# Layer-norm statistics moved to the Vector engine's batch-norm instructions, with the input loads, root passes and transposed-copy step reordered to match

A Trainium2 kernel in raw Bass, reviewed for correctness before it was run.

## The reference

~~~python
import numpy as np
import jax
import jax.numpy as jnp
def _softmax(x, axis=-1):
    return jax.nn.softmax(x, axis=axis)
def _gelu(x):
    return jax.nn.gelu(x, approximate=True)
def _silu(x):
    return jax.nn.silu(x)
def _sigmoid(x):
    return jax.nn.sigmoid(x)
def _layernorm(x, axis=-1, eps=1e-05):
    m = jnp.mean(x, axis=axis, keepdims=True)
    v = jnp.var(x, axis=axis, keepdims=True)
    return (x - m) / jnp.sqrt(v + eps)
def _scatter_add(tgt, idx, src, axis=0):
    return tgt.at[idx].add(src)
def _segment_sum(src, seg, n):
    return jax.ops.segment_sum(src, seg, n)
kernel_name = 'mk_prb_d1_jaxref_r8_ddfff2'
def setup_inputs(seed: int=0):
    np.random.seed(seed)
    _w = jnp.asarray
    def _L0_attn_setup():
        import jax, jax.numpy as jnp
        import numpy as np
        D_MODEL = 128
        N_HEADS = 16
        HEAD_DIM = D_MODEL // N_HEADS
        ROPE_BASE = 10000.0
        def _rope(q, k):
            S, Dh = (q.shape[1], q.shape[-1])
            inv_freq = 1.0 / ROPE_BASE ** (jnp.arange(0, Dh, 2, dtype=jnp.float32) / Dh)
            t = jnp.arange(S, dtype=jnp.float32)
            freqs = jnp.outer(t, inv_freq)
            emb = jnp.concatenate([freqs, freqs], axis=-1)
            cos = jnp.cos(emb)[None, :, None, :]
            sin = jnp.sin(emb)[None, :, None, :]
            def rotate_half(v):
                v1, v2 = (v[..., :Dh // 2], v[..., Dh // 2:])
                return jnp.concatenate([-v2, v1], axis=-1)
            return (q * cos + rotate_half(q) * sin, k * cos + rotate_half(k) * sin)
        key = jax.random.key(seed)
        ks = jax.random.split(key, 5)
        B, S = (1, 512)
        scale = 1.0 / np.sqrt(D_MODEL)
        x = jax.random.normal(ks[0], (B, S, D_MODEL), dtype=jnp.float32)
        Wq = jax.random.normal(ks[1], (D_MODEL, D_MODEL), dtype=jnp.float32) * scale
        Wk = jax.random.normal(ks[2], (D_MODEL, D_MODEL), dtype=jnp.float32) * scale
        Wv = jax.random.normal(ks[3], (D_MODEL, D_MODEL), dtype=jnp.float32) * scale
        Wo = jax.random.normal(ks[4], (D_MODEL, D_MODEL), dtype=jnp.float32) * scale
        return {'x': x, 'Wq': Wq, 'Wk': Wk, 'Wv': Wv, 'Wo': Wo}
    _L0_attn_in = _L0_attn_setup()
    def _L0_ffn_setup():
        import jax, jax.numpy as jnp
        import numpy as np
        B, N, C, F, E, K = (2, 256, 128, 512, 8, 2)
        key = jax.random.key(seed)
        k = jax.random.split(key, 6)
        xavier1 = float(np.sqrt(6.0 / (C + F)))
        xavier2 = float(np.sqrt(6.0 / (F + C)))
        return {'x': jax.random.normal(k[0], (B, N, C), dtype=jnp.float32), 'router_w': jax.random.normal(k[1], (E, C), dtype=jnp.float32) * 0.01, 'w1': jax.random.uniform(k[2], (E, F, C), dtype=jnp.float32, minval=-xavier1, maxval=xavier1), 'b1': jnp.zeros((E, F), dtype=jnp.float32), 'w2': jax.random.uniform(k[3], (E, C, F), dtype=jnp.float32, minval=-xavier2, maxval=xavier2), 'b2': jnp.zeros((E, C), dtype=jnp.float32)}
    _L0_ffn_in = _L0_ffn_setup()
    _d = {'L0_attn_x': _L0_attn_in['x'], 'L0_attn_Wq': _L0_attn_in['Wq'], 'L0_attn_Wk': _L0_attn_in['Wk'], 'L0_attn_Wv': _L0_attn_in['Wv'], 'L0_attn_Wo': _L0_attn_in['Wo'], 'L0_ffn_router_w': _L0_ffn_in['router_w'], 'L0_ffn_w1': _L0_ffn_in['w1'], 'L0_ffn_b1': _L0_ffn_in['b1'], 'L0_ffn_w2': _L0_ffn_in['w2'], 'L0_ffn_b2': _L0_ffn_in['b2']}
    _x0 = _d['L0_attn_x']
    _d['L0_attn_x'] = jax.random.normal(jax.random.fold_in(jax.random.key(seed), 1), (4, 1024, 128), dtype=_x0.dtype)
    del _x0
    return _d
def reference(L0_attn_x, L0_attn_Wq, L0_attn_Wk, L0_attn_Wv, L0_attn_Wo, L0_ffn_router_w, L0_ffn_w1, L0_ffn_b1, L0_ffn_w2, L0_ffn_b2):
    def _L0_attn_ref(x, Wq, Wk, Wv, Wo):
        import jax, jax.numpy as jnp
        import numpy as np
        D_MODEL = 128
        N_HEADS = 16
        HEAD_DIM = D_MODEL // N_HEADS
        ROPE_BASE = 10000.0
        def _rope(q, k):
            S, Dh = (q.shape[1], q.shape[-1])
            inv_freq = 1.0 / ROPE_BASE ** (jnp.arange(0, Dh, 2, dtype=jnp.float32) / Dh)
            t = jnp.arange(S, dtype=jnp.float32)
            freqs = jnp.outer(t, inv_freq)
            emb = jnp.concatenate([freqs, freqs], axis=-1)
            cos = jnp.cos(emb)[None, :, None, :]
            sin = jnp.sin(emb)[None, :, None, :]
            def rotate_half(v):
                v1, v2 = (v[..., :Dh // 2], v[..., Dh // 2:])
                return jnp.concatenate([-v2, v1], axis=-1)
            return (q * cos + rotate_half(q) * sin, k * cos + rotate_half(k) * sin)
        B, S, _ = x.shape
        H, Dh = (N_HEADS, HEAD_DIM)
        q = (x @ Wq.T).reshape(B, S, H, Dh)
        k = (x @ Wk.T).reshape(B, S, H, Dh)
        v = (x @ Wv.T).reshape(B, S, H, Dh)
        q, k = _rope(q, k)
        scale = 1.0 / np.sqrt(Dh)
        scores = jnp.einsum('bqhd,bkhd->bhqk', q, k) * scale
        causal = jnp.triu(jnp.ones((S, S), dtype=bool), k=1)
        scores = jnp.where(causal, -jnp.inf, scores)
        attn = jax.nn.softmax(scores, axis=-1)
        out = jnp.einsum('bhqk,bkhd->bqhd', attn, v).reshape(B, S, H * Dh)
        return out @ Wo.T
    def _L0_ffn_ref(x, router_w, w1, b1, w2, b2):
        import jax, jax.numpy as jnp
        import numpy as np
        B, N, C, F, E, K = (2, 256, 128, 512, 8, 2)
        Bb, Nn, Cc = x.shape
        x_flat = x.reshape(-1, Cc)
        logits = jnp.einsum('tc,ec->te', x_flat, router_w)
        probs = jax.nn.softmax(logits, axis=-1)
        top_w, top_idx = jax.lax.top_k(probs, K)
        top_w = top_w / (jnp.sum(top_w, axis=-1, keepdims=True) + 1e-09)
        h = jnp.einsum('tc,efc->tef', x_flat, w1) + b1[None]
        h = jax.nn.relu(h)
        y = jnp.einsum('tef,ecf->tec', h, w2) + b2[None]
        sel = jnp.take_along_axis(y, top_idx[:, :, None], axis=1)
        out = jnp.einsum('tkc,tk->tc', sel, top_w)
        return out.reshape(Bb, Nn, Cc)
    x = L0_attn_x
    xn = _layernorm(x, axis=-1)
    x = x + _L0_attn_ref(xn, L0_attn_Wq, L0_attn_Wk, L0_attn_Wv, L0_attn_Wo) + _L0_ffn_ref(xn, L0_ffn_router_w, L0_ffn_w1, L0_ffn_b1, L0_ffn_w2, L0_ffn_b2)
    return x
_drawn_inputs = setup_inputs
def setup_inputs(seed=0):
    import zlib
    import numpy as np
    out = dict(_drawn_inputs(seed))
    spreads = {'L0_ffn_b1': (0.0, 0.1), 'L0_ffn_b2': (0.0, 0.1)}
    factors = {}
    for name, (base, spread) in spreads.items():
        noise = np.random.default_rng([zlib.crc32(name.encode()), seed]).standard_normal(out[name].shape)
        drawn = base * np.exp(spread * noise) if base else spread * noise
        out[name] = jnp.asarray(drawn.astype(out[name].dtype))
    for name, factor in factors.items():
        out[name] = (out[name] * factor).astype(out[name].dtype)
    return out
~~~

## The kernel before

This version passed the check below.

Parts that the change does not touch are left out, as marked.

~~~python
from contextlib import ExitStack
import concourse.bass as bass
from concourse import mybir
F32 = mybir.dt.float32
BF16 = mybir.dt.bfloat16
I32 = mybir.dt.int32
ACT = mybir.ActivationFunctionType
ALU = mybir.AluOpType
AX_X = mybir.AxisListType.X
P = 128
B, S, C = 4, 1024, 128
T = S // P
NT = B * T
H, DH = 16, 8
HG = 4
G = H // HG
UNITS = B * G
E, F = 8, 512
FC = F // P
HALF = 512
PARTS = 3
KROWS = PARTS * PARTS * DH
KALL = KROWS + 2
SCALE = DH ** -0.5
BIG = 1e30
EPS = 1e-5
SLOTS = 2 * B * S
ROUND = P
TILES = SLOTS // P + E
WIDE = F + FC + F
LAST = UNITS - G
class Steps:
    def __init__(self, eng, sem, base=0):
        self.eng, self.sem, self.base, self.n = eng, sem, base, 0
    def done(self, ins):
        ins.then_inc(self.sem, 1)
        self.n += 1
    def settle(self):
        self.eng.wait_ge(self.sem, self.base + self.n)
def past(n):
    return not (isinstance(n, int) and n == 0)
def more(u, n):
    return not isinstance(u, int) or u + n < UNITS
def all_units(eng, unit, between_first=None, before_last=None):
    for r in range(G):
        unit(r, r)
# ... lines 47 to 55 left out
def all_tiles(eng, tile):
# ... lines 57 to 61 left out
    for r in range(4):
        tile(TILES - 4 + r, r)
def more_sequences(b):
    return not isinstance(b, int) or b + 1 < B
def max_items():
# ... lines 67 to 90 left out
def block_program(nc, x, w_projs, router, w_experts, b2, rope_t, consts, out,
                  parts_d, heads_d, slots_in_d, slots_out_d, sums_d):
    ctx = ExitStack()
    with ctx:
        def sb(name, shape, dt=F32):
            return ctx.enter_context(nc.sbuf_tensor(name, shape, dt))
        def psum(name, shape):
            return ctx.enter_context(nc.psum_tensor(name, shape, F32))
        def sem(name):
            return ctx.enter_context(nc.semaphore(name))
        ITEMS, STEPS = max_items(), attention_steps()
        NI, NS = len(ITEMS), len(STEPS)
        MI = NI + 1
        early = sb("early", [P, E * WIDE])
        x_all = early[:, 0:NT * C].rearrange("p (t c) -> p t c", c=C)
        tq, tk, qr, kr = (early[:, NT * C + i * S:NT * C + (i + 1) * S] for i in range(4))
        w_all = early[:]
        xn_all = sb("xn_all", [P, NT, C])
        acc = xn_all
        tiles_s = sb("tiles_s", [P, T, C])
        xn = tiles_s[:]
        staged = sb("staged", [P, 2, WIDE])
        sq = staged[:, 0, 0:T * C].rearrange("p (t c) -> p t c", c=C)
        total_x, minus_mean, var, std, rstd = (staged[:, 1, i * NT:(i + 1) * NT] for i in range(5))
        xnT = sb("xnT", [P, S])
        qsplit = sb("qsplit", [P, PARTS, S], BF16)
        ksplit = sb("ksplit", [P, PARTS, S], BF16)
        tabs = sb("tabs", [P, 2, S])
        cos_s, sin_s = tabs[:, 0, :], tabs[:, 1, :]
        b2_blk = tabs[:].rearrange("p a (t c) -> p (a t) c", c=C)
        w_proj = sb("w_proj", [P, 6, C])
        w_router = sb("w_router", [P, E])
        v_all = sb("v_all", [P, UNITS, T, HG * DH])
        logits = sb("logits", [P, NT, E])
        rt = [staged[:, 0, i * NT * E:(i + 1) * NT * E].rearrange(
            "p (t e) -> p t e", e=E) for i in range(4)]
        rt2 = [staged[:, 1, i * NT * E:(i + 1) * NT * E] for i in range(4)]
        below = xnT[:, 0:TILES * E].rearrange("p (j e) -> p j e", e=E)
        ends = xnT[:, TILES * E:TILES * (E + 1)]
        gates = logits
        share = sb("share", [P, 2, NT])
        r_s = sb("r_s", [P, 4, NT])
        r_e = sb("r_e", [P, 4, E])
        r_i = sb("r_i", [P, 2, E], I32)
        slot = sb("slot", [P, 2, NT], I32)
        expert = sb("expert", [P, TILES], I32)
        NCONST = 3 * P + E + NT * E + TILES
        const_s = sb("const_s", [P, NCONST])
        ident = const_s[:, 0:P]
        em8 = const_s[:, 3 * P:3 * P + E]
        inner = const_s[:, 3 * P + E:3 * P + E + NT * E]
        starts = const_s[:, 3 * P + E + NT * E:NCONST]
        ident_b = sb("ident_b", [P, P], BF16)
        mask_b = sb("mask_b", [P, P], BF16)
        before_b = sb("before_b", [P, P], BF16)
        ones_b = sb("ones_b", [P, P], BF16)
        chosen_b = rt2[3].bitcast(BF16)[:, 0:NT * E]
        eps_s = sb("eps_s", [P, 1])
        zeros = sb("zeros", [P, C])
        stacks = [sb(f"stack{i}", [P, 2, HG, S], BF16) for i in range(4)]
        qstk = [t[0:KALL, 0, :, :] for t in stacks]
        kstk = [t[0:KALL, 1, :, :] for t in stacks]
        probs = [sb(f"probs{i}", [P, HG, HALF]) for i in range(3)]
        vst = [sb(f"vst{i}", [P, T, HG, 32]) for i in range(2)]
        oraw = [xnT[:, i * HALF:(i + 1) * HALF] for i in range(2)]
        mx = [sb(f"mx{i}", [P, HG, T]) for i in range(2)]
        mneg = [sb(f"mneg{i}", [P, P], BF16) for i in range(2)]
        mrow = [sb(f"mrow{i}", [2 * HG * T, P], BF16) for i in range(2)]
        gT = ksplit[:].rearrange("p a s -> p (a s)").bitcast(F32)[:, 8 * C:10 * C].rearrange(
            "p (a q) -> p a q", q=P)
        xt = [tiles_s[:, i, :] for i in range(4)]
        xtT = [tiles_s[:, 4 + i, :] for i in range(2)]
        w_s = [staged[:, i, :] for i in range(2)]
        hid = [qsplit[:].rearrange("p a s -> p (a s)").bitcast(F32)[:, i * F:(i + 1) * F] for i in range(2)]
        yst = [ksplit[:].rearrange("p a s -> p (a s)").bitcast(F32)[:, i * C:(i + 1) * C] for i in range(4)]
        got = [ksplit[:].rearrange("p a s -> p (a s)").bitcast(F32)[:, (4 + i) * C:(5 + i) * C] for i in range(4)]
        late = [t[:].rearrange("p a h s -> p (a h s)").bitcast(F32) for t in stacks[0:2]]
        heads_s = [late[b // 2][:, (b % 2) * 2 * S:(b % 2) * 2 * S + S] for b in range(B)]
        over_s = [late[b // 2][:, (b % 2) * 2 * S + S:(b % 2 + 1) * 2 * S] for b in range(B)]
        sums_s = tiles_s[:, 0:B, :]
        bank = ctx.enter_context(nc.psum_tensor("bank", [P, 8, HALF], F32))
        pair = [bank[:, 2 * i:2 * i + 2, :].rearrange("p a b -> p (a b)") for i in range(4)]
        st = [bank[:, i, :] for i in range(3)]
        pv = bank[:, 3, :]
        ms = [pair[2], pair[3]]
        names = """x_loaded w_loaded tab_loaded const_loaded ln_summed ln_mean ln_squared ln_std
        ln_rstd xn_ready xn_kept xnT_made xnT_ready q_made qs_made k_made ks_made v_made logits_made v_copied
        logits_copied roped q_first q_rest k_first k_rest q_split k_split q_used qs_used k_used ks_used
        scratch_written zeros_ready slots_zeroed
        consts_ready pool_step rt_step rt_shifted rt_exped chosen_ready counted gT_made routed scattered
        scores_made scores_read mneg_ready
        diag_seen scoresT_made probs_made diag_masked probs_used heads_copied v_staged
        experts_loaded w1_free w1_staged w2_free w2_staged xT_made xT_ready h_made hid_low hid_high y_made y_copied
        acc_loaded b2_zeroed b2_loaded combined sums_loaded sums_inverted sums_stored
        att_ready proj_made out_stored""".split()
        s = {n: sem(n) for n in names}
        xt_loaded = [sem(f"xt_loaded{i}") for i in range(4)]
        y_stored = [sem(f"y_stored{i}") for i in range(4)]
        gathered = [sem(f"gathered{i}") for i in range(4)]
        late_loaded = [sem(f"late_loaded{i}") for i in range(B)]
        mrow_stored = [sem(f"mrow_stored{i}") for i in range(2)]
# ... lines 192 to 194 left out
        FIRST, TURN = 8, 7
        LEAD = 2
        plan = plan_items(ITEMS, STEPS, FIRST, TURN)
        HALFWAY = (LAST + 1) * MI + sum(ahead == 2 for step in plan for ahead, _ in step)
        def st_of(n):
            return st[n % 3]
        def gather_order(n):
            return n // 4 * 2 + n % 2, n // 2 % 2
        @block.sync
        def _(sp):
            def load_x(b):
                sp.dma_start(x_all[:, b * T:(b + 1) * T, :],
                             x[b * S:(b + 1) * S, :].rearrange("(t p) c -> p t c", p=P)).then_inc(s["x_loaded"], 16)
            load_x(0)
            sp.dma_start(const_s[:], consts).then_inc(s["const_loaded"], 16)
            sp.dma_start(w_proj[:], w_projs).then_inc(s["w_loaded"], 16)
            sp.dma_start(w_router[:], router).then_inc(s["w_loaded"], 16)
            for n in range(2):
                sp.dma_start(tabs[:, n, :], rope_t[n:n + 1, :, :].broadcast_to([H, DH, S])
                             ).then_inc(s["tab_loaded"], 16)
            for b in range(1, B):
                sp.wait_ge(s["x_loaded"], 16 * b)
                load_x(b)
            def keep_sequence(b):
                sp.wait_ge(s["xn_ready"], b + 1)
                sp.dma_start(xn_all[:, bass.ds(b * T, T), :], xn).then_inc(s["xn_kept"], 16)
                for n, (ready, tile) in enumerate(((s["q_split"], qsplit), (s["k_split"], ksplit))):
                    sp.wait_ge(ready, b + 1)
                    for a in range(PARTS):
                        sp.dma_start(parts_d[n, bass.ds(b * G, G), :, a, :, :].rearrange("g h d s -> (g h) d s"),
                                     tile[:, a, :]).then_inc(s["scratch_written"], 16)
            def load_stacks(u, r):
                def rows(n, at, part, count):
                    src = parts_d[n, bass.ds(u, 1), :, part:part + count, :, :].rearrange("o h a d s -> (o a d) h s")
                    sp.dma_start((qstk, kstk)[n][r][at * DH:(at + count) * DH, :, :], src).then_inc(stack_loaded[r], 16)
                for turn in range(PARTS):
# ... lines 231 to 279 left out
            def load_acc():
                sp.wait_ge(s["scattered"], 16 * 2 * NT)
                sp.dma_start(acc[:], x.rearrange("(t p) c -> p t c", p=P)).then_inc(s["acc_loaded"], 16)
            def load_tile(j, r):
                sp.dma_start(xt[r], slots_in_d[bass.ds(j * P, P), :]).then_inc(xt_loaded[r], 16)
            def store_tile(j, r):
                sp.wait_ge(s["y_copied"], j + 1)
                sp.dma_start(slots_out_d[bass.ds(j * P, P), :], yst[r]).then_inc(y_stored[r], 16)
            def tile(j, r):
                if past(j):
# ... lines 290 to 301 left out
            sp.wait_ge(s["consts_ready"], 1)
            sp.wait_ge(s["scratch_written"], 16 * 2 * PARTS)
            for u in range(3):
                load_stacks(u, u)
            with sp.Fori(1, B) as b:
                keep_sequence(b)
            sp.wait_ge(s["zeros_ready"], 1)
            sp.dma_start(slots_in_d.rearrange("(j p) c -> p j c", p=P),
                         zeros[:].unsqueeze(1).broadcast_to([P, TILES, C])).then_inc(s["slots_zeroed"], 16)
            sp.wait_ge(s["scratch_written"], 16 * 2 * PARTS * B)
            store_max_rows(0, 0)
            all_units(sp, unit, before_tiles, experts)
            sp.wait_ge(heads_stored[0], 64 * UNITS)
            sp.wait_ge(heads_stored[1], 64 * UNITS)
            load_sums(B - 1)
            spread_sums(B - 1)
            for b in range(B):
                sp.wait_ge(s["scores_read"], UNITS * MI + b + 1)
                sp.wait_ge(s["combined"], 2 * T * (b + 1))
                sp.dma_start(out[b * S:(b + 1) * S, :].rearrange("(t p) c -> p t c", p=P),
                             acc[:, b * T:(b + 1) * T, :]).then_inc(s["out_stored"], 16)
            sp.wait_ge(s["out_stored"], 16 * B)
        @block.gpsimd
        def _(pool):
            k = Steps(pool, s["pool_step"])
            k.done(pool.memset(eps_s[:], EPS))
            k.settle()
            pool.memset(zeros[:], 0.0).then_inc(s["zeros_ready"], 1)
            pool.wait_ge(s["zeros_ready"], 1)
            def rests(b):
                for first, rest, r, parts, n in (("q_first", "q_rest", qr, qsplit, 1),
                                                 ("k_first", "k_rest", kr, ksplit, 2)):
                    pool.wait_ge(s["roped"], 2 * b + n)
                    pool.wait_ge(s[first], 2 * b + 1)
                    pool.tensor_tensor(r, r, parts[:, 0, :], ALU.subtract).then_inc(s[rest], 1)
            pool.wait_ge(s["const_loaded"], 16)
            k.done(pool.tensor_copy(ident_b[:], ident))
            k.settle()
            k.done(pool.tensor_copy(mask_b[:], const_s[:, P:2 * P]))
            k.settle()
            k.done(pool.tensor_copy(before_b[:], const_s[:, 2 * P:3 * P]))
            k.settle()
            k.done(pool.memset(ones_b[:], 1.0))
            k.settle()
            for i in range(4):
                k.done(pool.memset(kstk[i][64:KALL, :, :], 1.0))
                k.settle()
            for i in range(2):
                k.done(pool.memset(mneg[i][:], 0.0))
                k.settle()
            pool.sem_inc(s["consts_ready"], 1)
# ... lines 353 to 377 left out
            def unit(u, r):
# ... lines 379 to 382 left out
                for n, (c, kb, q0) in enumerate(STEPS):
                    if kb >= 4 * c:
# ... lines 385 to 390 left out
                        d = c * 4 + kb - 4 * c
                        if isinstance(u, int):
                            for n in range(2 * (8 * r + d), 2 * (8 * r + d) + 2):
                                scatter(n) if u < G else gather(n)
            def before_last():
                for r in range(4):
                    pool.wait_ge(y_stored[r], 16 * TILES // 4)
            pool.wait_ge(s["v_copied"], B)
            stage_v(0, 0)
            pool.wait_ge(s["slots_zeroed"], 16)
            pool.wait_ge(s["routed"], 1)
            pool.wait_ge(s["xn_kept"], 16 * B)
            all_units(pool, unit, None, before_last)
        @block.scalar
        def _(act):
            def spread(b):
                act.wait_ge(s["ln_mean"], 1 if isinstance(b, int) and b == 0 else 2)
                if past(b):
                    act.wait_ge(s["ln_squared"], b)
                for t in range(T):
                    col = bass.ds(b * T + t, 1)
                    last = nc.scalar.activation(sq[:, t, :], x_all[:, col, :].rearrange("p o c -> p (o c)"),
                                                ACT.Square, bias=minus_mean[:, col], accum_out=var[:, col])
                last.then_inc(s["ln_squared"], 1)
                act.wait_ge(s["ln_squared"], b + 1)
                cols = bass.ds(b * T, T)
                nc.scalar.activation(std[:, cols], var[:, cols], ACT.Sqrt, bias=eps_s[:], scale=1.0 / C
                                     ).then_inc(s["ln_std"], 1)
            def sequence(b):
                act.wait_ge(s["xnT_made"], b + 1)
                if past(b):
                    act.wait_ge(s["v_made"], b)
                nc.scalar.copy(xnT[:], pair[0]).then_inc(s["xnT_ready"], 1)
                if more_sequences(b):
                    spread(b + 1)
                if past(b):
                    act.wait_ge(s["scratch_written"], 16 * 2 * PARTS * b)
                act.wait_ge(s["roped"], 2 * b + 1)
                nc.scalar.copy(qsplit[:, 0, :], qr).then_inc(s["q_first"], 1)
                act.wait_ge(s["roped"], 2 * b + 2)
                nc.scalar.copy(ksplit[:, 0, :], kr).then_inc(s["k_first"], 1)
                act.wait_ge(s["logits_made"], b + 1)
                nc.scalar.copy(logits[:, bass.ds(b * T, T), :],
                               pair[2][:, 0:T * E].rearrange("p (t e) -> p t e", e=E)).then_inc(s["logits_copied"], 1)
                act.wait_ge(s["v_made"], b + 1)
                nc.scalar.copy(v_all[:, bass.ds(b * G, G), :, :].rearrange("p g t e -> p t g e"),
                               pair[1].rearrange("p (t g e) -> p t g e", t=T, g=G)).then_inc(s["v_copied"], 1)
                act.wait_ge(s["q_rest"], b + 1)
                nc.scalar.copy(qsplit[:, 1, :], qr).then_inc(s["q_first"], 1)
                act.wait_ge(s["k_rest"], b + 1)
                nc.scalar.copy(ksplit[:, 1, :], kr).then_inc(s["k_first"], 1)
            act.wait_ge(s["pool_step"], 1)
            spread(0)
            sequence(0)
            with act.Fori(1, B - 1) as b:
                sequence(b)
            sequence(B - 1)
            act.wait_ge(s["rt_shifted"], 1)
            nc.scalar.activation(rt[1], rt[0], ACT.Exp).then_inc(s["rt_exped"], 1)
            def unit(u, begin=0, end=NS):
                for n in range(begin, end):
                    c, kb, q0 = STEPS[n]
                    if n >= 3 or past(u):
                        act.wait_ge(s["probs_used"], u * NS + n - 2)
                    for h in range(HG):
                        at = n * HG + h
                        act.wait_ge(s["scoresT_made"], u * (NS * HG) + at + 1)
                        nc.scalar.activation(probs[n % 3][:, h, q0:HALF], st_of(at)[:, 0:HALF - q0], ACT.Exp,
                                             scale=SCALE).then_inc(s["probs_made"], 1)
            def tile_T(j, r):
                act.wait_ge(s["xT_made"], j + 1)
                nc.scalar.copy(xtT[r % 2], ms[r % 2][:, 2 * P:3 * P]).then_inc(s["xT_ready"], 1)
            def stage_w1(j, r):
                e = act.value_load(expert[0:1, bass.ds(j, 1)], min_val=0, max_val=E - 1)
                if not isinstance(j, int) or j >= 2:
                    act.wait_ge(s["h_made"], 2 * (j - 1))
                    act.wait_ge(s["hid_low"], 2 * (j - 1))
                    act.wait_ge(s["hid_high"], 2 * (j - 1))
                    act.sem_inc(s["w1_free"], 1)
                nc.scalar.copy(w_s[r % 2][:, 0:F + FC], early[:, bass.ds(e * WIDE, F + FC)]).then_inc(s["w1_staged"], 1)
            def tile(j, r):
                if not isinstance(j, int) or j + 1 < TILES:
# ... lines 473 to 477 left out
                for f in range(FC // 2):
                    nc.scalar.activation(hid[r % 2][:, f * P:(f + 1) * P], ms[r % 2][:, f * P:(f + 1) * P], ACT.Relu,
                                         bias=w_s[r % 2][:, F + f:F + f + 1]).then_inc(s["hid_low"], 1)
                if not isinstance(j, int) or j + 1 < TILES:
                    tile_T(j + 1, r + 1)
            def experts():
# ... lines 484 to 486 left out
                all_tiles(act, tile)
            unit(0)
            with act.Fori(1, LAST) as u:
                unit(u)
            unit(LAST, 0, LEAD)
            experts()
            unit(LAST, LEAD)
            with act.Fori(LAST + 1, UNITS) as u:
                unit(u)
        @block.vector
        def _(dve):
            v = nc.vector
            def row_means(n, begin, end):
                dve.wait_ge(s["x_loaded"], 16 * end)
                cols = slice(begin * T, end * T)
                v.reduce_sum(total_x[:, cols], x_all[:, cols, :], AX_X).then_inc(s["ln_summed"], 1)
                dve.wait_ge(s["ln_summed"], n)
                v.tensor_scalar(minus_mean[:, cols], total_x[:, cols], -1.0 / C, None, ALU.mult
                                ).then_inc(s["ln_mean"], 1)
            def normalise(b):
                dve.wait_ge(s["ln_std"], b + 1)
                cols = bass.ds(b * T, T)
                v.reciprocal(rstd[:, cols], std[:, cols]).then_inc(s["ln_rstd"], 1)
                dve.wait_ge(s["ln_rstd"], b + 1)
                if past(b):
                    dve.wait_ge(s["xnT_made"], b)
                    dve.wait_ge(s["xn_kept"], 16 * b)
                for t in range(T):
                    col = bass.ds(b * T + t, 1)
                    last = v.tensor_scalar(xn[:, t, :],
                                           x_all[:, col, :].rearrange("p o c -> p (o c)"),
                                           minus_mean[:, col], rstd[:, col], ALU.add, ALU.mult)
                last.then_inc(s["xn_ready"], 1)
            def rope(b, made, mades, used, useds, split, ps, pss, t, r):
                dve.wait_ge(s[made], b + 1)
                if past(b):
                    dve.wait_ge(s[split], b)
                v.tensor_tensor(t, ps, cos_s, ALU.mult).then_inc(s[used], 1)
                dve.wait_ge(s[mades], b + 1)
                v.tensor_tensor(r, pss, sin_s, ALU.mult).then_inc(s[useds], 1)
                dve.wait_ge(s[used], b + 1)
                dve.wait_ge(s[useds], b + 1)
                v.tensor_tensor(r, r, t, ALU.add).then_inc(s["roped"], 1)
            def sequence(b):
                rope(b, "q_made", "qs_made", "q_used", "qs_used", "q_split", pair[1], pair[2], tq, qr)
                if more_sequences(b):
                    normalise(b + 1)
                rope(b, "k_made", "ks_made", "k_used", "ks_used", "k_split", pair[3], pair[0], tk, kr)
                for first, rest, split, r, parts in (("q_first", "q_rest", "q_split", qr, qsplit),
                                                     ("k_first", "k_rest", "k_split", kr, ksplit)):
                    dve.wait_ge(s[first], 2 * b + 2)
                    dve.wait_ge(s[rest], b + 1)
                    v.tensor_tensor(parts[:, 2, :], r, parts[:, 1, :], ALU.subtract).then_inc(s[split], 1)
            row_means(1, 0, 1)
            normalise(0)
            row_means(2, 1, B)
            dve.wait_ge(s["tab_loaded"], 16 * 2)
            sequence(0)
            with dve.Fori(1, B - 1) as b:
                sequence(b)
            sequence(B - 1)
            k = Steps(dve, s["rt_step"])
            def wide(t):
                return t.unsqueeze(2).broadcast_to([P, NT, E])
            def step(ins):
                k.done(ins)
                k.settle()
            em = em8.unsqueeze(1).broadcast_to([P, NT, E])
            m0, m1, one1, one2 = rt
            dve.wait_ge(s["logits_copied"], B)
            dve.wait_ge(s["const_loaded"], 16)
            dve.wait_ge(s["xn_ready"], B)
            step(v.reduce_max(r_s[:, 0, :], logits[:], AX_X))
            v.tensor_tensor(m0, logits[:], wide(r_s[:, 0, :]), ALU.subtract).then_inc(s["rt_shifted"], 1)
            dve.wait_ge(s["rt_exped"], 1)
            step(v.reduce_sum(r_s[:, 1, :], m1, AX_X))
            step(v.reciprocal(r_s[:, 0, :], r_s[:, 1, :]))
            step(v.tensor_tensor(m1, m1, wide(r_s[:, 0, :]), ALU.mult))
# ... lines 565 to 579 left out
            step(v.tensor_tensor(m1, one2, wide(share[:, 1, :]), ALU.mult))
            v.tensor_tensor(gates[:], gates[:], m1, ALU.add).then_inc(s["chosen_ready"], 1)
            total, upto, place, _ = rt2
            et = "p (e t) -> p e t"
# ... lines 584 to 602 left out
            for n, one in enumerate((one1, one2)):
                step(v.tensor_tensor(m0, one, place, ALU.mult))
                step(v.reduce_sum(r_s[:, n, :], m0, AX_X))
                step(v.tensor_copy(slot[:, n, :], r_s[:, n, :]))
            dve.wait_ge(s["v_made"], B)
            step(v.tensor_tensor(below, r_e[:, 1, :].unsqueeze(1).broadcast_to([P, TILES, E]),
                                 starts.unsqueeze(2).broadcast_to([P, TILES, E]), ALU.is_le))
            step(v.reduce_sum(ends, below, AX_X))
            step(v.tensor_scalar(expert[:], ends, float(E - 1), None, ALU.min))
            dve.wait_ge(s["gT_made"], 1)
            dve.wait_ge(s["scratch_written"], 16 * 2 * PARTS * B)
            v.tensor_copy(gT.rearrange("p a b -> p (a b)"), bank[:, 1, 0:2 * P]).then_inc(s["routed"], 1)
            dve.wait_ge(s["consts_ready"], 1)
            def read_item(u, r, n):
# ... lines 617 to 620 left out
                src = at[:, 0:w] if len(hs) == 1 else at[:, 0:len(hs) * step].rearrange(
                    "p (h w) -> p h w", w=step)[:, :, 0:w]
                v.reduce_max(mx[r % 2][:, hs[0]:hs[-1] + 1, qb], src, AX_X).then_inc(s["scores_read"], 1)
            def split_max(u, r):
                dve.wait_ge(s["scores_read"], u * MI + NI)
                m = mx[r % 2][:].rearrange("p h t -> p (h t)")
                w = HG * T
                neg = mneg[r % 2]
                v.tensor_scalar(neg[:, 0:w], m, -1.0, None, ALU.mult).then_inc(s["mneg_ready"], 1)
                dve.wait_ge(s["mneg_ready"], 2 * u + 1)
                v.scalar_tensor_tensor(neg[:, w:2 * w], m, -1.0, neg[:, 0:w], ALU.mult, ALU.subtract
                                       ).then_inc(s["mneg_ready"], 1)
            def copy_rows(u, r):
                dve.wait_ge(s["scores_made"], u * MI + MI)
                dve.wait_ge(s["mneg_ready"], 2 * u + 2)
                if not isinstance(u, int) or u >= 2:
                    dve.wait_ge(mrow_stored[r % 2], 16 * u if r % 2 == 0 else 16 * (u - 1))
                src = ms[(r * MI + NI) % 2][0:2 * HG * T, 0:P // 2].bitcast(BF16)
                v.tensor_copy(mrow[r % 2][:], src).then_inc(s["scores_read"], 1)
# ... lines 640 to 667 left out
            def combine(n):
# ... lines 669 to 673 left out
                v.scalar_tensor_tensor(acc[:, t, :], got[n % 4], share[:, k2, t:t + 1], acc[:, t, :], ALU.mult,
                                       ALU.add).then_inc(s["combined"], 1)
            def invert_sums(b):
                dve.wait_ge(s["sums_loaded"], 16 * (b + 1) if b == B - 1 else 16 * (B - 1))
                v.reciprocal(sums_s[:, b, :], sums_s[:, b, :]).then_inc(s["sums_inverted"], 1)
            def finish_heads(b):
                dve.wait_ge(late_loaded[b], 32)
                v.tensor_tensor(heads_s[b], heads_s[b], over_s[b], ALU.mult).then_inc(s["att_ready"], 1)
            def add_projection(b):
                dve.wait_ge(s["proj_made"], b + 1)
                dve.wait_ge(s["combined"], 2 * T * (b + 1))
                a = acc[:, b * T:(b + 1) * T, :].rearrange("p t c -> p (t c)")
                v.tensor_tensor(a, ms[(UNITS * MI + b) % 2], a, ALU.add).then_inc(s["scores_read"], 1)
            def expert_of(j):
                return dve.value_load(expert[0:1, bass.ds(j, 1)], min_val=0, max_val=E - 1)
# ... lines 689 to 699 left out
            def tile(j, r):
# ... lines 701 to 704 left out
                for f in range(FC // 2, FC):
                    v.tensor_scalar(hid[r % 2][:, f * P:(f + 1) * P],
                                    ms[r % 2][:, HALF + (f - 2) * P:HALF + (f - 1) * P],
                                    w_s[r % 2][:, F + f:F + f + 1], 0.0, ALU.add, ALU.max).then_inc(s["hid_high"], 1)
                following = not isinstance(j, int) or j + 1 < TILES
                if following:
# ... lines 711 to 732 left out
        def _(pe):
            mm = nc.tensor.matmul
            pe.wait_ge(s["const_loaded"], 16)
            pe.wait_ge(s["w_loaded"], 16 * 2)
            def sequence(b):
                pe.wait_ge(s["xn_ready"], b + 1)
                if past(b):
                    pe.wait_ge(s["ks_used"], b)
                for t in range(T):
                    last = nc.tensor.transpose(pair[0][:, t * P:(t + 1) * P], xn[:, t, :], ident)
                last.then_inc(s["xnT_made"], 1)
                pe.wait_ge(s["xnT_ready"], b + 1)
                for w, ps, made, free in ((0, 1, "q_made", "v_copied"), (1, 2, "qs_made", "logits_copied"),
                                          (2, 3, "k_made", "k_used"), (3, 0, "ks_made", None)):
                    if free and past(b):
                        pe.wait_ge(s[free], b)
                    for c in range(2):
                        last = mm(pair[ps][:, c * HALF:(c + 1) * HALF], w_proj[:, w, :],
                                  xnT[:, c * HALF:(c + 1) * HALF], start=True, stop=True)
                    last.then_inc(s[made], 1)
                pe.wait_ge(s["qs_used"], b + 1)
                for t in range(T):
                    last = mm(pair[2][:, t * E:(t + 1) * E], xnT[:, t * P:(t + 1) * P], w_router[:],
                              start=True, stop=True)
                last.then_inc(s["logits_made"], 1)
                pe.wait_ge(s["q_used"], b + 1)
                for t in range(T):
                    last = mm(pair[1][:, t * C:(t + 1) * C], xnT[:, t * P:(t + 1) * P], w_proj[:, 4, :],
                              start=True, stop=True)
                last.then_inc(s["v_made"], 1)
            sequence(0)
            with pe.Fori(1, B) as b:
# ... lines 765 to 768 left out
            mm(bank[:, 0, 0:NT * E], before_b[:], chosen_b, start=True, stop=True)
            mm(bank[:, 0, NT * E:2 * NT * E], ones_b[:], chosen_b, start=True, stop=True).then_inc(s["counted"], 1)
            pe.wait_ge(s["chosen_ready"], 2)
            for a in range(2):
                last = nc.tensor.transpose(bank[:, 1, a * P:(a + 1) * P],
                                           gates[:, a * NT // 2:(a + 1) * NT // 2, :].rearrange("p t e -> p (t e)"),
                                           ident)
            last.then_inc(s["gT_made"], 1)
            def score_item(u, r, n):
                qb, hs, step = ITEMS[n]
# ... lines 779 to 782 left out
                for i, h in enumerate(hs):
# ... lines 784 to 788 left out
                    last = mm(at[:, i * step + qb * P:i * step + w], ident_b[:], mask_b[:], start=False, stop=True)
                last.then_inc(s["scores_made"], 1)
            def turn_max(u, r):
                pe.wait_ge(s["mneg_ready"], 2 * u + 2)
# ... lines 793 to 803 left out
            def products(u, r, n):
# ... lines 805 to 812 left out
                for h in range(HG):
                    last = mm(pv[32 * h:32 * h + 32, q0:HALF], vst[r % 2][:, kb, h, :], probs[n % 3][:, h, q0:HALF],
                              start=kb == 0, stop=kb == 4 * c + 3)
                last.then_inc(s["probs_used"], 1)
            def unit(u, r):
                for j in range(NS):
# ... lines 819 to 836 left out
            LOADS = 3 * PARTS - 1
# ... lines 838 to 841 left out
            def hidden(j, r):
# ... lines 843 to 845 left out
                for f in range(FC):
# ... lines 847 to 849 left out
                    if f % 2:
                        last.then_inc(s["h_made"], 1)
            def turn_tile(j, r):
                pe.wait_ge(xt_loaded[r % 4], 4 * (j - r % 4) + 16)
# ... lines 854 to 856 left out
            def results(j, r):
# ... lines 858 to 862 left out
                for f in range(FC):
                    last = mm(pv[:, 0:C], hid[r % 2][:, f * P:(f + 1) * P],
                              w_s[r % 2][:, F + FC + f * C:F + FC + (f + 1) * C], start=f == 0, stop=f == FC - 1)
                last.then_inc(s["y_made"], 1)
            def tile(j, r):
                hidden(j, r)
# ... lines 869 to 879 left out
            def project(b):
                at = ms[(UNITS * MI + b) % 2]
                pe.wait_ge(s["att_ready"], b + 1)
                pe.wait_ge(s["scores_read"], UNITS * MI + b - 1)
                pe.wait_ge(s["b2_loaded"], 16 * (NT // 2))
                for t0 in range(0, T, 4):
                    ps = at[:, t0 * C:(t0 + 4) * C]
# ... lines 887 to 889 left out
                    for t in range(4):
                        last = mm(ps[:, t * C:(t + 1) * C], heads_s[b][:, (t0 + t) * P:(t0 + t + 1) * P],
                                  w_proj[:, 5, :], start=False, stop=t == 3)
                last.then_inc(s["proj_made"], 1)
            pe.wait_ge(s["routed"], 1)
            pe.wait_ge(s["v_copied"], B)
            pe.wait_ge(s["logits_copied"], B)
            pe.wait_ge(s["k_used"], B)
# ... lines 898 to 913 left out
def kernel(L0_attn_x, L0_attn_Wq, L0_attn_Wk, L0_attn_Wv, L0_attn_Wo, L0_ffn_router_w, L0_ffn_w1, L0_ffn_b1,
# ... lines 915 to 925 left out
    consts = np.concatenate([
        np.eye(P), np.triu(np.full((P, P), -BIG), k=1), np.triu(np.ones((P, P)), k=1),
        np.tile(np.arange(E) - E, (P, 1)), np.tile(np.arange(NT) > 0, (P, E)),
        np.tile(np.arange(TILES) * P, (P, 1))], axis=1).astype(np.float32)
# ... lines 930 to 942 left out
    args = [nc.dram_tensor(f"in_{n}", a.shape, mybir.dt.from_np(a.dtype), kind="ExternalInput").ap()
            for n, a in arrays.items()]
    args.append(nc.dram_tensor("out_0", (B * S, C), F32, kind="ExternalOutput").ap())
    args.append(nc.dram_tensor("parts_d", (2, UNITS, HG, PARTS, DH, S), BF16, kind="Internal").ap())
    args.append(nc.dram_tensor("heads_d", (UNITS, HG, DH + 1, S), F32, kind="Internal").ap())
    args.append(nc.dram_tensor("slots_in_d", (TILES * P, C), F32, kind="Internal").ap())
    args.append(nc.dram_tensor("slots_out_d", (TILES * P, C), F32, kind="Internal").ap())
    args.append(nc.dram_tensor("sums_d", (B, H, S), F32, kind="Internal").ap())
# ... lines 951 to 954 left out
~~~

## The change

The change computes each row's mean and variance with `bn_stats` and `bn_aggr` on the Vector engine, replacing the row sums there and the eight ScalarE `Square` passes per sequence. ScalarE then needs only three `Sqrt` instructions, all issued before its main loop, with small dummy activations placed so that table switches fall early. The second sequence of x is loaded ahead of the rope tables so that its statistics can start sooner. The `xnT` copy for the next sequence moves behind the `v_all` copy of the current one.

~~~diff
--- before.py
+++ after.py
@@ -109,10 +109,11 @@
         acc = xn_all
         tiles_s = sb("tiles_s", [P, T, C])
         xn = tiles_s[:]
         staged = sb("staged", [P, 2, WIDE])
-        sq = staged[:, 0, 0:T * C].rearrange("p (t c) -> p t c", c=C)
-        total_x, minus_mean, var, std, rstd = (staged[:, 1, i * NT:(i + 1) * NT] for i in range(5))
+        halves = staged[:, 1, 0:6 * NT].rearrange("p (t n) -> p t n", n=6)
+        mean_var = staged[:, 1, 6 * NT:8 * NT].rearrange("p (t n) -> p t n", n=2)
+        std, rstd = (staged[:, 1, i * NT:(i + 1) * NT] for i in (8, 9))
         xnT = sb("xnT", [P, S])
         qsplit = sb("qsplit", [P, PARTS, S], BF16)
         ksplit = sb("ksplit", [P, PARTS, S], BF16)
         tabs = sb("tabs", [P, 2, S])
@@ -145,8 +146,9 @@
         before_b = sb("before_b", [P, P], BF16)
         ones_b = sb("ones_b", [P, P], BF16)
         chosen_b = rt2[3].bitcast(BF16)[:, 0:NT * E]
         eps_s = sb("eps_s", [P, 1])
+        table_s = sb("table_s", [P, 2])
         zeros = sb("zeros", [P, C])
         stacks = [sb(f"stack{i}", [P, 2, HG, S], BF16) for i in range(4)]
         qstk = [t[0:KALL, 0, :, :] for t in stacks]
         kstk = [t[0:KALL, 1, :, :] for t in stacks]
@@ -172,12 +174,11 @@
         pair = [bank[:, 2 * i:2 * i + 2, :].rearrange("p a b -> p (a b)") for i in range(4)]
         st = [bank[:, i, :] for i in range(3)]
         pv = bank[:, 3, :]
         ms = [pair[2], pair[3]]
-        names = """x_loaded w_loaded tab_loaded const_loaded ln_summed ln_mean ln_squared ln_std
-        ln_rstd xn_ready xn_kept xnT_made xnT_ready q_made qs_made k_made ks_made v_made logits_made v_copied
+        names = """x_loaded w_loaded tab_loaded const_loaded ln_halves ln_stats ln_std ln_rstd xn_ready xn_kept xnT_made xnT_ready q_made qs_made k_made ks_made v_made logits_made v_copied
         logits_copied roped q_first q_rest k_first k_rest q_split k_split q_used qs_used k_used ks_used
-        scratch_written zeros_ready slots_zeroed
+        scratch_written zeros_ready slots_zeroed eps_ready table_loaded
         consts_ready pool_step rt_step rt_shifted rt_exped chosen_ready counted gT_made routed scattered
         scores_made scores_read mneg_ready
         diag_seen scoresT_made probs_made diag_masked probs_used heads_copied v_staged
         experts_loaded w1_free w1_staged w2_free w2_staged xT_made xT_ready h_made hid_low hid_high y_made y_copied
@@ -208,12 +209,13 @@
             load_x(0)
             sp.dma_start(const_s[:], consts).then_inc(s["const_loaded"], 16)
             sp.dma_start(w_proj[:], w_projs).then_inc(s["w_loaded"], 16)
             sp.dma_start(w_router[:], router).then_inc(s["w_loaded"], 16)
+            load_x(1)
             for n in range(2):
                 sp.dma_start(tabs[:, n, :], rope_t[n:n + 1, :, :].broadcast_to([H, DH, S])
                              ).then_inc(s["tab_loaded"], 16)
-            for b in range(1, B):
+            for b in range(2, B):
                 sp.wait_ge(s["x_loaded"], 16 * b)
                 load_x(b)
             def keep_sequence(b):
                 sp.wait_ge(s["xn_ready"], b + 1)
@@ -323,10 +325,9 @@
             sp.wait_ge(s["out_stored"], 16 * B)
         @block.gpsimd
         def _(pool):
             k = Steps(pool, s["pool_step"])
-            k.done(pool.memset(eps_s[:], EPS))
-            k.settle()
+            pool.memset(eps_s[:], EPS).then_inc(s["eps_ready"], 1)
             pool.memset(zeros[:], 0.0).then_inc(s["zeros_ready"], 1)
             pool.wait_ge(s["zeros_ready"], 1)
             def rests(b):
                 for first, rest, r, parts, n in (("q_first", "q_rest", qr, qsplit, 1),
@@ -402,28 +403,18 @@
             pool.wait_ge(s["xn_kept"], 16 * B)
             all_units(pool, unit, None, before_last)
         @block.scalar
         def _(act):
-            def spread(b):
-                act.wait_ge(s["ln_mean"], 1 if isinstance(b, int) and b == 0 else 2)
-                if past(b):
-                    act.wait_ge(s["ln_squared"], b)
-                for t in range(T):
-                    col = bass.ds(b * T + t, 1)
-                    last = nc.scalar.activation(sq[:, t, :], x_all[:, col, :].rearrange("p o c -> p (o c)"),
-                                                ACT.Square, bias=minus_mean[:, col], accum_out=var[:, col])
-                last.then_inc(s["ln_squared"], 1)
-                act.wait_ge(s["ln_squared"], b + 1)
-                cols = bass.ds(b * T, T)
-                nc.scalar.activation(std[:, cols], var[:, cols], ACT.Sqrt, bias=eps_s[:], scale=1.0 / C
-                                     ).then_inc(s["ln_std"], 1)
-            def sequence(b):
+            def roots(begin, end):
+                act.wait_ge(s["ln_stats"], end)
+                t = slice(begin * T, end * T)
+                nc.scalar.activation(std[:, t], mean_var[:, t, 1], ACT.Sqrt, bias=eps_s[:]).then_inc(s["ln_std"], 1)
+            def turned(b):
                 act.wait_ge(s["xnT_made"], b + 1)
                 if past(b):
                     act.wait_ge(s["v_made"], b)
                 nc.scalar.copy(xnT[:], pair[0]).then_inc(s["xnT_ready"], 1)
-                if more_sequences(b):
-                    spread(b + 1)
+            def sequence(b):
                 if past(b):
                     act.wait_ge(s["scratch_written"], 16 * 2 * PARTS * b)
                 act.wait_ge(s["roped"], 2 * b + 1)
                 nc.scalar.copy(qsplit[:, 0, :], qr).then_inc(s["q_first"], 1)
@@ -434,14 +425,21 @@
                                pair[2][:, 0:T * E].rearrange("p (t e) -> p t e", e=E)).then_inc(s["logits_copied"], 1)
                 act.wait_ge(s["v_made"], b + 1)
                 nc.scalar.copy(v_all[:, bass.ds(b * G, G), :, :].rearrange("p g t e -> p t g e"),
                                pair[1].rearrange("p (t g e) -> p t g e", t=T, g=G)).then_inc(s["v_copied"], 1)
+                if more_sequences(b):
+                    turned(b + 1)
                 act.wait_ge(s["q_rest"], b + 1)
                 nc.scalar.copy(qsplit[:, 1, :], qr).then_inc(s["q_first"], 1)
                 act.wait_ge(s["k_rest"], b + 1)
                 nc.scalar.copy(ksplit[:, 1, :], kr).then_inc(s["k_first"], 1)
-            act.wait_ge(s["pool_step"], 1)
-            spread(0)
+            act.wait_ge(s["eps_ready"], 1)
+            nc.scalar.activation(table_s[:, 0:1], eps_s[:], ACT.Sqrt).then_inc(s["table_loaded"], 1)
+            roots(0, 1)
+            roots(1, 2)
+            turned(0)
+            roots(2, B)
+            nc.scalar.activation(table_s[:, 1:2], eps_s[:], ACT.Exp).then_inc(s["table_loaded"], 1)
             sequence(0)
             with act.Fori(1, B - 1) as b:
                 sequence(b)
             sequence(B - 1)
@@ -495,17 +493,19 @@
                 unit(u)
         @block.vector
         def _(dve):
             v = nc.vector
-            def row_means(n, begin, end):
-                dve.wait_ge(s["x_loaded"], 16 * end)
-                cols = slice(begin * T, end * T)
-                v.reduce_sum(total_x[:, cols], x_all[:, cols, :], AX_X).then_inc(s["ln_summed"], 1)
-                dve.wait_ge(s["ln_summed"], n)
-                v.tensor_scalar(minus_mean[:, cols], total_x[:, cols], -1.0 / C, None, ALU.mult
-                                ).then_inc(s["ln_mean"], 1)
+            def row_stats(b):
+                dve.wait_ge(s["x_loaded"], 16 * (b + 1))
+                for t in range(b * T, (b + 1) * T):
+                    last = v.bn_stats(halves[:, t, :], x_all[:, t, :])
+                last.then_inc(s["ln_halves"], 1)
+                dve.wait_ge(s["ln_halves"], b + 1)
+                for t in range(b * T, (b + 1) * T):
+                    last = v.bn_aggr(mean_var[:, t, :], halves[:, t, :])
+                last.then_inc(s["ln_stats"], 1)
             def normalise(b):
-                dve.wait_ge(s["ln_std"], b + 1)
+                dve.wait_ge(s["ln_std"], b + 1 if isinstance(b, int) and b == 0 else 3)
                 cols = bass.ds(b * T, T)
                 v.reciprocal(rstd[:, cols], std[:, cols]).then_inc(s["ln_rstd"], 1)
                 dve.wait_ge(s["ln_rstd"], b + 1)
                 if past(b):
@@ -514,9 +514,9 @@
                 for t in range(T):
                     col = bass.ds(b * T + t, 1)
                     last = v.tensor_scalar(xn[:, t, :],
                                            x_all[:, col, :].rearrange("p o c -> p (o c)"),
-                                           minus_mean[:, col], rstd[:, col], ALU.add, ALU.mult)
+                                           mean_var[:, col, 0], rstd[:, col], ALU.subtract, ALU.mult)
                 last.then_inc(s["xn_ready"], 1)
             def rope(b, made, mades, used, useds, split, ps, pss, t, r):
                 dve.wait_ge(s[made], b + 1)
                 if past(b):
@@ -536,11 +536,13 @@
                                                      ("k_first", "k_rest", "k_split", kr, ksplit)):
                     dve.wait_ge(s[first], 2 * b + 2)
                     dve.wait_ge(s[rest], b + 1)
                     v.tensor_tensor(parts[:, 2, :], r, parts[:, 1, :], ALU.subtract).then_inc(s[split], 1)
-            row_means(1, 0, 1)
+            row_stats(0)
+            row_stats(1)
             normalise(0)
-            row_means(2, 1, B)
+            row_stats(2)
+            row_stats(3)
             dve.wait_ge(s["tab_loaded"], 16 * 2)
             sequence(0)
             with dve.Fori(1, B - 1) as b:
                 sequence(b)
~~~

## The check

The check is the build for the chip, then a run in the instruction-level simulator with its race detector on. The run must end, and the outputs must be finite and agree with the reference within bounds. The ways it can end:

A. it passes
B. a data race: two accesses to the same memory (SBUF, PSUM or DRAM) that nothing orders, a PSUM bank conflict among them
C. a semaphore race: a wait that different increments can meet, or an increment or clear that is not ordered with a wait and can change what the wait sees
D. deadlock or hang: instructions wait on each other for ever, whether the build finds the cycle, the simulator stops, or the run times out
E. NaN or inf turns up in an output or on the way
F. wrong values: finite, but they differ from the reference by more than the check allows
G. a read of memory that was never written or still holds another tile's data, or an access out of bounds
H. the build refuses the kernel: no space, an operand or instruction that the hardware rules do not allow, or a check of the builder such as low-precision accumulation
I. the chip stops the program with an error

## The review, before the run

**Statistics buffers.** In `staged[:, 1]`, `halves` takes columns 0:192, `mean_var` 192:256, `std` 256:288 and `rstd` 288:320. They are disjoint and lie inside WIDE = 1028. Each `bn_stats` reads 128 elements and writes six; `bn_aggr` turns those six into mean and variance. Between them stands `dve.wait_ge(s["ln_halves"], b + 1)`.

**Numerics.** `Sqrt(var + eps)` with scale 1 replaces scale 1/C on a sum of squares. `ALU.subtract` with the mean replaces `ALU.add` with its negative. Both match the reference.

**Roots.** `ln_stats` reaches 4, and `roots` waits for 1, 2 and 4. `ln_std` reaches 3. `normalise(0)` waits for 1 and later calls wait for 3. `normalise(0)` reads only columns written before that first increment. Safe.

**Reuse by routing.** `rt2` overlays these statistics. ScalarE's last read of `mean_var` precedes `ln_std` = 3, which DVE has waited for, and DVE also waits `xn_ready` ≥ B. Safe.

**Reordered ScalarE.** `turned(b + 1)` needs `xnT_made` b+2. That needs `xn_ready` b+2 and `ks_used` b+1, both reached before DVE waits for the second `q_first`. `v_copied` and `logits_copied` of b come earlier on ScalarE, so PE's pair[1] and pair[2] waits can be met. The overwrite of `xnT` is held by `v_made`. No cycle.

**Startup.** `turned(0)` depends on `normalise(0)`, which needs only `roots(0, 1)`. `roots(2, B)` needs `ln_stats` 4, and DVE reaches that after `normalise(0)` without needing ScalarE again. `eps_ready` replaces the `pool_step` wait, and `Steps` counts itself, so losing one step is harmless in the visible code.

**Build.** `table_s` adds 8 bytes. The visible SBUF tensors total about 212,200 bytes per partition against roughly 212,990 usable, tight but fitting. There is one semaphore more in total. The strided `[P, 1]` scalar `mean_var[:, col, 0]` and stepped input `mean_var[:, t, 1]` look legal.

**Input loads: the least trusted place.** Previously every load after the first was preceded by `sp.wait_ge(s["x_loaded"], 16 * b)`, so only one x load was in flight. Now `load_x(0)` and `load_x(1)` both go out with no wait on `x_loaded` between them, and both increment that semaphore by 16. The loop with the wait begins at `range(2, B)`.

DVE starts with `row_stats(0)`, whose wait is `dve.wait_ge(s["x_loaded"], 16 * (0 + 1))`. Up to 32 increments can be outstanding at that wait. For example, ten from sequence 0 plus six from sequence 1 give 16 while part of `x_all[:, 0:T, :]` is still unwritten.

The Trainium skill's page "DMA: Bandwidth & Descriptors" says completion is not FIFO per issuing engine, and that two in-flight DMAs sharing a semaphore can satisfy a wait meant for the first. Issuing both from SP therefore gives no order.

The other thresholds hold. The wait for 32 needs both loads and precedes `load_x(2)`. The wait for 48 covers only `load_x(2)`, because `load_x(3)` itself waits for 48. The wait for 64 is the total.

The rest of the visible code avoids this pattern. `w_loaded` and `tab_loaded` are waited on only at their totals. `xt_loaded`, `y_stored` and `late_loaded` have a semaphore per slot. `sums_loaded` waits for the whole group of B − 1 loads. Nothing closes the suspicion for `x_loaded` ≥ 16.

A detector that tracks which increments can meet a wait should report it there. The same fault could be reported as a data race on `x_all`. If the simulator lands same-queue DMAs in order and the detector trusts that, the kernel would pass.

Chances: A 13%, B 5%, C 75%, D 2%, E 1%, F 1%, G 1%, H 2%, I 0%.

Forecast: C

## The result

The version failed with a semaphore race.

~~~text
SemaphoreRace: DVE (I-2969) waits for semaphore $100 x_loaded >= 16, which can be met by SP (I-52) (incremented it to 16) and also by SP (I-56) (incremented it to 32): on hardware the wait may pass after either.
~~~

## The repair

A later version passed the same check. Against the failing version:

~~~diff
--- before.py
+++ after.py
@@ -169,28 +169,29 @@
         late = [t[:].rearrange("p a h s -> p (a h s)").bitcast(F32) for t in stacks[0:2]]
         heads_s = [late[b // 2][:, (b % 2) * 2 * S:(b % 2) * 2 * S + S] for b in range(B)]
         over_s = [late[b // 2][:, (b % 2) * 2 * S + S:(b % 2 + 1) * 2 * S] for b in range(B)]
         sums_s = tiles_s[:, 0:B, :]
         bank = ctx.enter_context(nc.psum_tensor("bank", [P, 8, HALF], F32))
         pair = [bank[:, 2 * i:2 * i + 2, :].rearrange("p a b -> p (a b)") for i in range(4)]
         st = [bank[:, i, :] for i in range(3)]
         pv = bank[:, 3, :]
         ms = [pair[2], pair[3]]
-        names = """x_loaded w_loaded tab_loaded const_loaded ln_halves ln_stats ln_std ln_rstd xn_ready xn_kept xnT_made xnT_ready q_made qs_made k_made ks_made v_made logits_made v_copied
+        names = """w_loaded tab_loaded const_loaded ln_halves ln_stats ln_std ln_rstd xn_ready xn_kept xnT_made xnT_ready q_made qs_made k_made ks_made v_made logits_made v_copied
         logits_copied roped q_first q_rest k_first k_rest q_split k_split q_used qs_used k_used ks_used
         scratch_written zeros_ready slots_zeroed eps_ready table_loaded
         consts_ready pool_step rt_step rt_shifted rt_exped chosen_ready counted gT_made routed scattered
         scores_made scores_read mneg_ready
         diag_seen scoresT_made probs_made diag_masked probs_used heads_copied v_staged
         experts_loaded w1_free w1_staged w2_free w2_staged xT_made xT_ready h_made hid_low hid_high y_made y_copied
         acc_loaded b2_zeroed b2_loaded combined sums_loaded sums_inverted sums_stored
         att_ready proj_made out_stored""".split()
         s = {n: sem(n) for n in names}
+        x_loaded = [sem(f"x_loaded{b}") for b in range(B)]
         xt_loaded = [sem(f"xt_loaded{i}") for i in range(4)]
         y_stored = [sem(f"y_stored{i}") for i in range(4)]
         gathered = [sem(f"gathered{i}") for i in range(4)]
         late_loaded = [sem(f"late_loaded{i}") for i in range(B)]
         mrow_stored = [sem(f"mrow_stored{i}") for i in range(2)]
         stack_loaded = [sem(f"stack_loaded{i}") for i in range(4)]
         heads_stored = [sem(f"heads_stored{i}") for i in range(2)]
         block = ctx.enter_context(nc.Block())
         FIRST, TURN = 8, 7
@@ -199,29 +200,28 @@
         HALFWAY = (LAST + 1) * MI + sum(ahead == 2 for step in plan for ahead, _ in step)
         def st_of(n):
             return st[n % 3]
         def gather_order(n):
             return n // 4 * 2 + n % 2, n // 2 % 2
         @block.sync
         def _(sp):
             def load_x(b):
                 sp.dma_start(x_all[:, b * T:(b + 1) * T, :],
-                             x[b * S:(b + 1) * S, :].rearrange("(t p) c -> p t c", p=P)).then_inc(s["x_loaded"], 16)
+                             x[b * S:(b + 1) * S, :].rearrange("(t p) c -> p t c", p=P)).then_inc(x_loaded[b], 16)
             load_x(0)
             sp.dma_start(const_s[:], consts).then_inc(s["const_loaded"], 16)
             sp.dma_start(w_proj[:], w_projs).then_inc(s["w_loaded"], 16)
             sp.dma_start(w_router[:], router).then_inc(s["w_loaded"], 16)
             load_x(1)
             for n in range(2):
                 sp.dma_start(tabs[:, n, :], rope_t[n:n + 1, :, :].broadcast_to([H, DH, S])
                              ).then_inc(s["tab_loaded"], 16)
             for b in range(2, B):
-                sp.wait_ge(s["x_loaded"], 16 * b)
                 load_x(b)
             def keep_sequence(b):
                 sp.wait_ge(s["xn_ready"], b + 1)
                 sp.dma_start(xn_all[:, bass.ds(b * T, T), :], xn).then_inc(s["xn_kept"], 16)
                 for n, (ready, tile) in enumerate(((s["q_split"], qsplit), (s["k_split"], ksplit))):
                     sp.wait_ge(ready, b + 1)
                     for a in range(PARTS):
                         sp.dma_start(parts_d[n, bass.ds(b * G, G), :, a, :, :].rearrange("g h d s -> (g h) d s"),
                                      tile[:, a, :]).then_inc(s["scratch_written"], 16)
@@ -489,19 +489,19 @@
             unit(LAST, 0, LEAD)
             experts()
             unit(LAST, LEAD)
             with act.Fori(LAST + 1, UNITS) as u:
                 unit(u)
         @block.vector
         def _(dve):
             v = nc.vector
             def row_stats(b):
-                dve.wait_ge(s["x_loaded"], 16 * (b + 1))
+                dve.wait_ge(x_loaded[b], 16)
                 for t in range(b * T, (b + 1) * T):
                     last = v.bn_stats(halves[:, t, :], x_all[:, t, :])
                 last.then_inc(s["ln_halves"], 1)
                 dve.wait_ge(s["ln_halves"], b + 1)
                 for t in range(b * T, (b + 1) * T):
                     last = v.bn_aggr(mean_var[:, t, :], halves[:, t, :])
                 last.then_inc(s["ln_stats"], 1)
             def normalise(b):
                 dve.wait_ge(s["ln_std"], b + 1 if isinstance(b, int) and b == 0 else 3)
~~~

## Which parts matter

Each of these was run through the same check:

- only the part of the repair at lines 188 to 188 (from `xt_loaded = [sem(f"xt_loaded{i}") for i in range(4)]`) of the failing version: failed with a semaphore race, as before
- only the part of the repair at lines 218 to 218 (from `sp.wait_ge(s["x_loaded"], 16 * b)`) of the failing version: failed with a semaphore race, as before
- the repair without its part at lines 178 to 178 (from `names = """x_loaded w_loaded tab_loaded const_loaded ln_halves ln_stat`) of the failing version: passed the check

## Why

The fault lies between two loads on the SP queue and one wait on the Vector engine. The change put `load_x(1)` right after the `w_router` load and started the guarded loop at `for b in range(2, B):`. The old loop ran `sp.wait_ge(s["x_loaded"], 16 * b)` before `load_x(1)`. The new code issues `load_x(1)` with no wait after `load_x(0)`.

Both loads end in `.then_inc(s["x_loaded"], 16)`, so up to 32 increments can be outstanding. DVE begins with `row_stats(0)`, whose wait is `dve.wait_ge(s["x_loaded"], 16 * (b + 1))`, that is 16. Nothing on SP makes the second load follow the first one's completion, or DVE's wait.

The tool says exactly this. The wait for `x_loaded >= 16` can be met by I-52, which brings the count to 16, and by I-56, which brings it to 32. In code order SP issues `load_x(0)`, `const_s`, `w_proj`, `w_router`, `load_x(1)`. If each takes one instruction number, I-52 and I-56 are the first and fifth of these.

A count of 16 need not mean sixteen completions of the first load. The Trainium skill's page "DMA: Bandwidth & Descriptors" says each participating engine posts its own +1 and engines finish independently. Ten engines may have finished sequence 0, with six of those also done with sequence 1. That gives 16 while six engines still owe part of sequence 0.

The later thresholds are sound. The wait for 32 needs both loads, and `load_x(2)` is not issued until 32 is reached. `load_x(3)` likewise waits for 48, and 64 is the total.

The repair gives each sequence its own semaphore. Three lines carry the cure:
- `x_loaded = [sem(f"x_loaded{b}") for b in range(B)]`;
- `.then_inc(x_loaded[b], 16)` in `load_x`;
- `dve.wait_ge(x_loaded[b], 16)` in `row_stats`.

Each semaphore is incremented by one DMA only, and 16 is its total, so only that load can meet the wait. This cures the ordering and does not merely silence the checker.

The runs of parts agree. The list alone failed as before, since nothing used it. Removing `sp.wait_ge(s["x_loaded"], 16 * b)` alone also failed as before, because in the failing version that wait does not stand between the first two loads. Yet it cannot stay as it is: with `load_x` on the new semaphores nothing increments `s["x_loaded"]`, and, with that name kept in `names`, SP would stop at the wait for 32 (not run). With the wait gone, loads 2 and 3 are also free to overlap.

Dropping `x_loaded` from `names` has no part in the cure, since the repair without that edit passed. The increment line and the DVE wait were not run as separate parts.

The batch-norm statistics, the three root passes, `turned` and the table warm-ups are unchanged by the repair and are not involved.

Two smaller repairs look possible, both not run: put a wait for 16 back before `load_x(1)`, or make `row_stats(0)` wait for 32. Each gives up some of the early overlap.

The evidence does not show which bytes, if any, would have been read early, or whether the failing version's values were right in the simulator.

## On a chip

It could do harm on a chip: the Trainium skill's page "DMA: Bandwidth & Descriptors" reports stale reads on trn2 in a test where two in-flight DMAs shared a semaphore. Here `bn_stats` could read rows of `x_all` that have not landed and give wrong means and variances. This kernel was not run on a chip; one DMA engine would have to finish its share of the second x load, and of the three loads issued between, before another finishes its share of the first, and how often that happens is not shown.

## The review in hindsight

The forecast and the cause were both right. The deciding step was to compare the old and new order on SP: "Now `load_x(0)` and `load_x(1)` both go out with no wait on `x_loaded` between them". The review then set the first DVE threshold, 16, against the 32 increments that could be outstanding.

It did not accept queue order as an answer, and its ten-plus-six example is a reachable state even when each engine finishes its loads in order. It also checked the thresholds 32, 48 and 64 and found only the wait for 16 unsafe, and the wait for 16 is the one the tool names.

It kept the possible data race on `x_all` apart, at a small chance, without changing the letter.

## What to carry to other kernels

When a load is issued earlier, look at which wait used to stand before it and what that wait protected. For every wait on a semaphore that several DMAs increment, add up all increments, landed or in flight, that nothing holds back until the threshold is reached; if the sum exceeds the threshold, the wait may pass before the transfers it is meant for have landed. Issue order on one queue does not help, so give each transfer in flight its own semaphore, wait only for the total, or hold the later transfer back until the threshold is reached.
